# Dense count blocks stored to DRAM and reloaded in four pieces, with per-piece semaphores and a new store schedule

A Trainium2 kernel in raw Bass, reviewed for correctness before it was run.

## The reference

~~~python
import numpy as np
import jax
import jax.numpy as jnp
def _softmax(x, axis=-1):
    return jax.nn.softmax(x, axis=axis)
def _gelu(x):
    return jax.nn.gelu(x, approximate=True)
def _silu(x):
    return jax.nn.silu(x)
def _sigmoid(x):
    return jax.nn.sigmoid(x)
def _layernorm(x, axis=-1, eps=1e-05):
    m = jnp.mean(x, axis=axis, keepdims=True)
    v = jnp.var(x, axis=axis, keepdims=True)
    return (x - m) / jnp.sqrt(v + eps)
def _scatter_add(tgt, idx, src, axis=0):
    return tgt.at[idx].add(src)
def _segment_sum(src, seg, n):
    return jax.ops.segment_sum(src, seg, n)
kernel_name = 'mk_gnn_resnorm_d1_gnn_r16_9d0d69'
def setup_inputs(seed: int=0):
    np.random.seed(seed)
    _w = jnp.asarray
    def _rec_inputs():
        import jax
        import jax.numpy as jnp
        _gk = jax.random.key(seed)
        x = -0.0003713 + 1 * jax.random.normal(jax.random.fold_in(_gk, 1), (6250, 256), jnp.float32)
        src = jax.random.randint(jax.random.fold_in(_gk, 2), (100000,), 0, 6250, jnp.int32)
        dst = jax.random.randint(jax.random.fold_in(_gk, 3), (100000,), 0, 6250, jnp.int32)
        _o = jnp.argsort(dst, stable=True)
        src = src[_o]
        dst = dst[_o]
        return (x, src, dst)
    x, src, dst = _rec_inputs()
    def _L0_gnn_setup():
        import jax, jax.numpy as jnp
        import numpy as np
        N_NODES = 3125
        def _gcn_layer(h_in, W, b, src, dst, norm_edge, n_nodes):
            h = h_in @ W
            msg = h[src] * norm_edge[:, None]
            agg = jax.ops.segment_sum(msg, dst, num_segments=n_nodes)
            return agg + b
        key = jax.random.key(seed)
        ks = jax.random.split(key, 8)
        n, c_in, c_out = (N_NODES, 256, 256)
        hid = 2 * c_out
        E = 50000
        x = jax.random.normal(ks[0], (n, c_in), dtype=jnp.float32)
        edge_index = jax.random.randint(ks[1], (2, E), 0, n, dtype=jnp.int64)
        def glorot(k, fan_in, fan_out):
            s = jnp.sqrt(6.0 / (fan_in + fan_out)).astype(jnp.float32)
            return jax.random.uniform(k, (fan_in, fan_out), jnp.float32, -s, s)
        return {'x': x, 'edge_index': edge_index, 'W1': glorot(ks[2], c_in, hid), 'b1': jnp.zeros((hid,), jnp.float32), 'W2': glorot(ks[3], hid, hid), 'b2': jnp.zeros((hid,), jnp.float32), 'W3': glorot(ks[4], hid, c_out), 'b3': jnp.zeros((c_out,), jnp.float32)}
    _L0_gnn_all = _L0_gnn_setup()
    _L0_gnn_in = {k: v for k, v in _L0_gnn_all.items() if k in ('W1', 'b1', 'W2', 'b2', 'W3', 'b3')}
    del _L0_gnn_all
    return {'x': x, 'src': src, 'dst': dst, 'L0_gnn_W1': _L0_gnn_in['W1'], 'L0_gnn_b1': _L0_gnn_in['b1'], 'L0_gnn_W2': _L0_gnn_in['W2'], 'L0_gnn_b2': _L0_gnn_in['b2'], 'L0_gnn_W3': _L0_gnn_in['W3'], 'L0_gnn_b3': _L0_gnn_in['b3']}
def reference(x, src, dst, L0_gnn_W1, L0_gnn_b1, L0_gnn_W2, L0_gnn_b2, L0_gnn_W3, L0_gnn_b3):
    import jax
    import jax.numpy as jnp
    def _L0_gnn_ref(x, edge_index, W1, b1, W2, b2, W3, b3):
        import jax, jax.numpy as jnp
        import numpy as np
        N_NODES = 3125
        def _gcn_layer(h_in, W, b, src, dst, norm_edge, n_nodes):
            h = h_in @ W
            msg = h[src] * norm_edge[:, None]
            agg = jax.ops.segment_sum(msg, dst, num_segments=n_nodes)
            return agg + b
        n = x.shape[0]
        loops = jnp.arange(n, dtype=edge_index.dtype)
        src = jnp.concatenate([edge_index[0], loops])
        dst = jnp.concatenate([edge_index[1], loops])
        deg = jax.ops.segment_sum(jnp.ones_like(dst, dtype=x.dtype), dst, num_segments=n)
        dinv = jnp.where(deg > 0, jax.lax.rsqrt(deg), 0.0)
        norm_edge = dinv[src] * dinv[dst]
        h = x
        for W, b in ((W1, b1), (W2, b2), (W3, b3)):
            h = jax.nn.relu(_gcn_layer(h, W, b, src, dst, norm_edge, n))
        return h
    edge_index = jnp.stack([src, dst])
    x = _layernorm(x + _L0_gnn_ref(x, edge_index, L0_gnn_W1, L0_gnn_b1, L0_gnn_W2, L0_gnn_b2, L0_gnn_W3, L0_gnn_b3), axis=-1)
    return x
_drawn_inputs = setup_inputs
def setup_inputs(seed=0):
    import zlib
    import numpy as np
    out = dict(_drawn_inputs(seed))
    spreads = {'L0_gnn_b1': (0.0, 0.267), 'L0_gnn_b2': (0.0, 0.1), 'L0_gnn_b3': (0.0, 0.1)}
    factors = {'L0_gnn_W1': 8.0}
    for name, (base, spread) in spreads.items():
        noise = np.random.default_rng([zlib.crc32(name.encode()), seed]).standard_normal(out[name].shape)
        drawn = base * np.exp(spread * noise) if base else spread * noise
        out[name] = jnp.asarray(drawn.astype(out[name].dtype))
    for name, factor in factors.items():
        out[name] = (out[name] * factor).astype(out[name].dtype)
    return out
~~~

## The kernel before

This version passed the check below.

Parts that the change does not touch are left out, as marked.

~~~python
from contextlib import ExitStack
import concourse.bass as bass
from concourse import mybir
from concourse.alu_op_type import AluOpType as ALU
F32 = mybir.dt.float32
BF16 = mybir.dt.bfloat16
I32 = mybir.dt.int32
ACT = mybir.ActivationFunctionType
AX = mybir.AxisListType
P = 128
SLOTS = 18
FRONT = 9
GROUPS = [range(0, 1), range(1, 3), range(3, 6), range(6, 9), range(9, 12), range(12, 15), range(15, 18)]
SURE = 16
ORDER = [*range(0, SURE - 1), *range(SURE, SLOTS), SURE - 1]
HOT_DVE = 32
HOT_ACT = 4
HALF = 64
SIDE = 4
HOT = HOT_DVE + HOT_ACT
LAST_PLACES = [(1, 2, 4), (3, 5, 5), (5, 9, 12)]
BIG = 1 << 20
DENSE = 24
QUAD = 4
PARTS = 3
NONE = 255
PAIRS = 8
LN_EPS = 1e-5
def gnn_program(nc, x, src, dst, W1, b1, W2, b2, W3, b3, out):
    N, C = x.shape
    E = src.shape[0]
    HID = W1.shape[1]
    T = -(-N // P)
    LAST = N - (T - 1) * P
    CH = -(-E // P)
    RA = -(-CH // P)
    COLS = RA * P
    WHOLE = E // P
    REST = E - WHOLE * P
    SWEEP = -(-CH // SLOTS)
    HALVES = 2 * T
    LATE = (T - 1) * P
    KC, KH = C // P, HID // P
    WIDTH = [C, HID, C]
    HSTEPS = -(-CH // (2 * HOT))
    XG = 7
    XSTEPS = T // XG
    GATHER = T - DENSE
    CHUNKS = DENSE * P // (P * QUAD)
    SPAN = P * QUAD // HALF
    PER_HALF = HALF // QUAD
    QUADS = T * QUAD
    BUILT_FROM = 5
    OVER = 2 * DENSE - (T - BUILT_FROM)
    SHIFTS = [64, 32, 16, 8, 4, 2, 1]
    X_BY = [(0, 1), (0, 2), (1, 1), (0, 3), (1, 2), (0, 4), (1, 3)]
    assert len(X_BY) == XSTEPS
    assert SWEEP * SLOTS <= COLS and CH + SLOTS <= COLS and 2 * HSTEPS * HOT <= COLS
    assert XG * XSTEPS == T and 1 < REST and 0 < LAST < P
    assert CHUNKS * SPAN == 2 * DENSE and T < HALF and (QUAD - 1) * HALF + T <= NONE and DENSE % 2 == 0
    assert COLS > CH + 1 and 2 * PAIRS == PER_HALF and 2 * CHUNKS == 3 * PAIRS // 2 and OVER == 4 and (T - BUILT_FROM) % 4 == 0 and GATHER == DENSE + 1
    ctx = ExitStack()
    with ctx:
        def sb(name, shape, dt=F32):
            return ctx.enter_context(nc.sbuf_tensor(name, shape, dt))
        def sem(name):
            return ctx.enter_context(nc.semaphore(name))
        table = [nc.dram_tensor(f"table{i}", (T * P, w), F32).ap() for i, w in enumerate(WIDTH)]
        places = nc.dram_tensor("places", (SLOTS, P), I32).ap()
        keys = nc.dram_tensor("keys", (COLS, P), I32).ap()
        built = nc.dram_tensor("built", (DENSE * P, T * P), BF16).ap()
# ... lines 72 to 91 left out
        HOT_WORDS = (HALF + HALVES) * HOT_DVE // 2
# ... lines 93 to 96 left out
        hot_l = works[:, at_l:at_l + PER_HALF * P // 2].bitcast(BF16).rearrange("p (b j) -> p b j", j=P)
        blocks = [works[:, 0:T * P // 2].bitcast(BF16).rearrange("p (h d) -> p h d", d=P),
                  rows_flat[:, SLOTS * C:SLOTS * C + T * P // 2].bitcast(BF16).rearrange("p (h d) -> p h d", d=P)]
        mask_words = sel[0:HALF, :, :].rearrange("p a b -> p (a b)")[:, 2 * P:2 * P + 2 * SPAN * P]
# ... lines 101 to 135 left out
        key_rows = sb("key_rows", [P, 2, CHUNKS], I32)
        bits = sb("bits", [P, len(SHIFTS), CHUNKS], I32)
        root = sb("root", [P, T])
        dinv = sb("dinv", [P, T])
# ... lines 140 to 166 left out
        xs = parts[:, :, :, :].rearrange("p t i c -> p (t i c)")[:, 0:2 * T * C].bitcast(F32).rearrange(
            "p (t c) -> p t c", c=C)
        making = [parts[:, :, :, :].rearrange("p t i c -> p (t i c)")[:, 2 * T * C + b * T * P:2 * T * C + (b + 1) * T * P].rearrange(
            "p (h d) -> p h d", d=P) for b in range(2)]
        assert 2 * T * C + 2 * T * P == T * PARTS * C and OVER * PARTS * C < 2 * T * C
        idx = sb("idx", [P, SLOTS], I32)
        acc = sb("acc", [P, HID])
# ... lines 174 to 184 left out
        ps_acc = ctx.enter_context(nc.psum_tensor("ps_acc", [P, HID], F32))
        ps_T = ctx.enter_context(nc.psum_tensor("ps_T", [P, HID], F32))
        ps_h = ctx.enter_context(nc.psum_tensor("ps_h", [P, 512], F32))
        ps_o = ctx.enter_context(nc.psum_tensor("ps_o", [P, HID], F32))
        ps_e = [ctx.enter_context(nc.psum_tensor(f"ps_e{i}", [P, 512], F32)) for i in range(2)]
        ps_d = ctx.enter_context(nc.psum_tensor("ps_d", [P, 512], F32))
        ps_l = ctx.enter_context(nc.psum_tensor("ps_l", [P, 512], F32))
# ... lines 192 to 246 left out
        back_ready = sem("back_ready")
        landed = [sem(f"landed{g}") for g in range(len(GROUPS))]
        opened = sem("opened")
        front_used = sem("front_used")
# ... lines 251 to 271 left out
        chunk_sums = sem("chunk_sums")
        firsts_done = sem("firsts_done")
        keys_made = sem("keys_made")
        keys_out = sem("keys_out")
        key_rows_done = sem("key_rows_done")
        kw_in = sem("kw_in")
        key_ready = sem("key_ready")
        key_turned = sem("key_turned")
        key_kept = sem("key_kept")
        hots_ready = sem("hots_ready")
        pair_built = sem("pair_built")
        pair_kept = sem("pair_kept")
        tile_stored = sem("tile_stored")
        split_step = sem("split_step")
        o_split = sem("o_split")
        part_ready = sem("part_ready")
        blocks_in = [sem(f"blocks_in{b}") for b in range(2)]
        dense_done = sem("dense_done")
        dense_taken = sem("dense_taken")
        own_d_in = sem("own_d_in")
        res_d_in = sem("res_d_in")
        acc_d_used = sem("acc_d_used")
        y_d_ready = sem("y_d_ready")
        y3_d_free = sem("y3_d_free")
        y_d_stored = sem("y_d_stored")
        block = ctx.enter_context(nc.Block())
        def nth(phase, t):
            return phase * T + t
        def nth_window(phase, t, per, w):
            return (phase * T + t) * per + w
        def of_gather(t):
            return 2 * t - 1
        def of_dense(j):
            return 2 * j + 2
        @block.sync
        def _(sp):
            def edge_loads(to, of, shift, edges_in):
                cut = [(RA - 1) * P * P + shift, WHOLE * P + shift]
                q = WHOLE - (RA - 1) * P
                sp.dma_start(to[:, 0:RA - 1, :],
                             of[shift:cut[0]].rearrange("(a q p) -> q a p", q=P, p=P)).then_inc(edges_in, 16)
                sp.dma_start(to[0:q, RA - 1, :],
                             of[cut[0]:cut[1]].rearrange("(q p) -> q p", p=P)).then_inc(edges_in, 16)
                sp.dma_start(to[q:q + 1, RA - 1, 0:REST - shift],
                             of[cut[1]:E].rearrange("(q p) -> q p", q=1)).then_inc(edges_in, 16)
            sp.sem_inc(made_free, 1)
            sp.sem_inc(y3_free, 1)
            sp.sem_inc(y3_d_free, 1)
            sp.sem_inc(tile_stored, 32)
            sp.wait_ge(cleared, 1)
            edge_loads(raw_dst, dst, 0, dst_in)
            sp.wait_ge(cleared, 2)
            edge_loads(raw_src, src, 0, src_in)
            sp.wait_ge(cleared, 3)
            edge_loads(raw_next, dst, 1, next_in)
            sp.wait_ge(cleared, 4)
            for g in range(XSTEPS):
                lo_t, hi_t = g * XG, (g + 1) * XG
                n = hi_t - lo_t - (g == XSTEPS - 1)
                sp.dma_start(xs[:, lo_t:lo_t + n, :],
                             x[lo_t * P:(lo_t + n) * P, :].rearrange("(t p) c -> p t c", p=P)).then_inc(x_in, 16)
            sp.dma_start(xs[0:LAST, T - 1, :], x[(T - 1) * P:N, :]).then_inc(x_in, 16)
            sp.wait_ge(place_done, 1)
            sp.dma_start(places[:, :], place[:, :]).then_inc(place_out, 16)
            sp.wait_ge(place_out, 16)
            sp.dma_start(src_wide, places.rearrange("(a k) p -> a k p", a=1).broadcast_to([P, SLOTS, P])).then_inc(wide_in, 16)
# ... lines 338 to 343 left out
                             xs[:, g * XG:(g + 1) * XG, :]).then_inc(table0_out, 16)
            def phases(per):
                for phase in range(3):
                    width = WIDTH[phase]
                    if phase == 0:
                        sp.wait_ge(table0_out, 16 * XSTEPS)
                    else:
                        sp.wait_ge(stored, 16 * T * phase)
                    def own_rows(t):
                        sp.wait_ge(acc_used, nth(phase, t) + 1)
                        sp.dma_start(acc[:, 0:width], table[phase][bass.ds(t * P, P), :]).then_inc(own_in, 16)
                    def store(t):
                        sp.wait_ge(made_ready, nth(phase, t) + 1)
                        w = WIDTH[phase + 1]
                        sp.dma_start(table[phase + 1][bass.ds(t * P, P), :], made[:, 0:w]).then_inc(stored, 16)
                        sp.wait_ge(stored, 16 * nth(phase, t) + 16)
                        sp.sem_inc(made_free, 1)
                    def store_built(j, of):
                        sp.wait_ge(pair_kept, 2 * PAIRS * (j + 1) + 2)
                        sp.dma_start(built[bass.ds(j * P, P), :], making[of].rearrange("p h d -> p (h d)")).then_inc(tile_stored, 16)
                    def residual(t, n, before):
                        if before is not None:
                            sp.wait_ge(y_step, 2 * before + 1)
                        sp.dma_start(res[0:n, :], x[bass.ds(t * P, n), :]).then_inc(res_in, 16)
                    def result(t, n):
                        sp.wait_ge(y_ready, t + 1)
                        sp.dma_start(out[bass.ds(t * P, n), :], y3[0:n, :]).then_inc(y_stored, 16)
                        sp.wait_ge(y_stored, 16 * t + 16)
                        sp.sem_inc(y3_free, 1)
                    def dense_rows(j, n, first=False):
                        if not first:
                            sp.wait_ge(acc_d_used, j)
                        sp.dma_start(acc_d, table[2][bass.ds((GATHER + j) * P, P), :]).then_inc(own_d_in, 16)
                        if not first:
                            sp.wait_ge(y_step, 2 * of_dense(j - 1) + 1)
                        sp.dma_start(res_d[0:n, :], x[bass.ds((GATHER + j) * P, n), :]).then_inc(res_d_in, 16)
                    def dense_result(j, n):
                        sp.wait_ge(y_d_ready, j + 1)
                        sp.dma_start(out[bass.ds((GATHER + j) * P, n), :], y3_d[0:n, :]).then_inc(y_d_stored, 16)
                        sp.wait_ge(y_d_stored, 16 * j + 16)
                        sp.sem_inc(y3_d_free, 1)
                    def rows_and_store(t):
                        own_rows(t)
                        store(t - 1)
                    own_rows(0)
                    if phase < 2 and per > 1:
                        with sp.Fori(1, T) as t:
                            rows_and_store(t)
                        store(T - 1)
                    elif phase == 0:
                        with sp.Fori(1, BUILT_FROM) as t:
                            rows_and_store(t)
                        with sp.Fori(0, (T - BUILT_FROM) // 4) as i:
                            for b in range(4):
                                rows_and_store(BUILT_FROM + 4 * i + b)
                                if b % 2 == 1:
                                    store_built(2 * i + b // 2, b // 2)
                        store(T - 1)
                    elif phase == 1:
                        for b in range(OVER):
                            rows_and_store(1 + b)
                            if b % 2 == 1:
                                store_built(DENSE - OVER // 2 + b // 2, b // 2)
                        with sp.Fori(OVER + 1, T) as t:
                            rows_and_store(t)
                        store(T - 1)
                    elif per > 1:
                        residual(0, P, None)
                        with sp.Fori(1, T - 1) as t:
                            own_rows(t)
                            residual(t, P, t - 1)
                            result(t - 1, P)
                        own_rows(T - 1)
                        residual(T - 1, LAST, T - 2)
                        result(T - 2, P)
                        result(T - 1, LAST)
                    else:
                        residual(0, P, None)
                        own_rows(1)
                        residual(1, P, 0)
                        dense_rows(0, P, True)
# ... lines 425 to 432 left out
                        residual(GATHER - 1, P, of_gather(GATHER - 2))
                        dense_rows(DENSE - 1, LAST)
                        result(GATHER - 2, P)
                        dense_result(DENSE - 2, P)
                        result(GATHER - 1, P)
                        dense_result(DENSE - 1, LAST)
                sp.wait_ge(stored, 16 * 2 * T)
                if per > 1:
                    sp.wait_ge(y_stored, 16 * T)
                else:
                    sp.wait_ge(y_stored, 16 * GATHER)
                    sp.wait_ge(y_d_stored, 16 * DENSE)
            sp.wait_ge(control_done, 1)
            general = sp.value_load(general_i[0:1, 0:1], min_val=0, max_val=1)
# ... lines 447 to 451 left out
        def _(pool):
# ... lines 453 to 477 left out
            def window(phase, v, need, nodes=T * P):
                pool.wait_ge(front_idx, v + 1)
                pool.sem_inc(pool_step, 1)
                if need is None:
                    gather(phase, 0, nodes)
# ... lines 483 to 486 left out
                pool.wait_ge(back_idx, v + 1)
                pool.sem_inc(pool_step, 1)
                for k in range(FRONT, SLOTS):
                    if need is None or k < SURE:
# ... lines 491 to 501 left out
            def one_window():
                for phase in range(3):
                    if phase == 0:
                        pool.wait_ge(table0_out, 16 * XSTEPS)
                        pool.sem_inc(pool_step, 1)
                    else:
                        pool.wait_ge(stored, 16 * (T * phase - 1))
                        pool.sem_inc(pool_step, 1)
                        window(phase, nth(phase, 0), None, LATE)
                        pool.wait_ge(stored, 16 * T * phase)
                        pool.sem_inc(pool_step, 1)
                    with pool.Fori(1, T if phase < 2 else GATHER) as t:
                        need = pool.value_load(need_i[0:1, bass.ds(t, 1)], min_val=0, max_val=99)
                        window(phase, nth(phase, t), need)
            def sweeps():
                for phase in range(3):
                    if phase == 0:
                        pool.wait_ge(table0_out, 16 * XSTEPS)
                    else:
                        pool.wait_ge(stored, 16 * T * phase)
                    pool.sem_inc(pool_step, 1)
                    if phase == 0:
                        with pool.Fori(1, SWEEP) as w:
# ... lines 525 to 535 left out
        def _(v_):
# ... lines 537 to 571 left out
            with v_.Fori(0, HSTEPS) as i:
                for b in range(2):
                    v_.wait_ge(hot_used, 2 * i + b + 1)
                    c0 = (2 * i + b) * HOT
                    def aside(of, wide):
                        return of[:, bass.ds(c0, HOT_DVE)].rearrange("p (k c) -> p k c", c=SIDE).unsqueeze(2).broadcast_to(
                            [P, HOT_DVE // SIDE, wide, SIDE])
                    v.tensor_tensor(hot_v[b][:, :, 0:HALF, :],
# ... lines 580 to 625 left out
            def prepare(n, t, base, part):
# ... lines 627 to 630 left out
                k = part * FRONT
                v.tensor_copy(idx[:, k:k + FRONT], srcT[:, bass.ds(base + k, FRONT)]).then_inc((front_idx, back_idx)[part], 1)
                v.scalar_tensor_tensor(sel[:, k:k + FRONT, :],
                                       numbers.unsqueeze(1).broadcast_to([P, FRONT, P]),
                                       firsts[:, bass.ds(t, 1)],
                                       dstT[:, bass.ds(base + k, FRONT)].unsqueeze(2).broadcast_to([P, FRONT, P]),
                                       ALU.add, ALU.is_equal).then_inc((front_ready, back_ready)[part], 1)
            v.tensor_scalar(tile_i[:, :], srcT[:, 0:SLOTS], P.bit_length() - 1, None, ALU.arith_shift_right)
# ... lines 639 to 649 left out
            for g, group in enumerate(GROUPS):
                if group[0] < FRONT:
                    v_.wait_ge(landed[g], 16 * len(group))
            v.tensor_tensor(rows[:, 0:FRONT, 0:C], rows[:, 0:FRONT, 0:C],
                            src_dinv[:, 0:FRONT].unsqueeze(2).broadcast_to([P, FRONT, C]), ALU.mult).then_inc(front_scaled, 1)
# ... lines 655 to 703 left out
            def normalize(acc_, t, used, used_to, res_, res_in_, n, seq, y3_, y3_free_, ready):
                v.scalar_tensor_tensor(y1[:, :], acc_, dinv[:, bass.ds(t, 1)], b3b[:, :], ALU.mult, ALU.add).then_inc(used, 1)
                v_.wait_ge(used, used_to)
                v_.wait_ge(res_in_, 16 * (n + 1))
                v.scalar_tensor_tensor(y2[:, :], y1[:, :], 0.0, res_, ALU.max, ALU.add).then_inc(y_step, 1)
                v_.wait_ge(y_step, 2 * seq + 1)
                v.bn_stats(stats[:, :], y2[:, :]).then_inc(y_step, 1)
                v_.wait_ge(y_step, 2 * seq + 2)
                v_.sem_inc(dve_step, 1)
                v.bn_aggr(mv[:, :], stats[:, :]).then_inc(var_ready, 1)
                v_.wait_ge(sd_ready, seq + 1)
                v.reciprocal(rstd[:, :], sd[:, :]).then_inc(var_ready, 1)
                v_.wait_ge(var_ready, 2 * seq + 2)
                v_.wait_ge(y3_free_, n + 1)
                v.tensor_scalar(y3_, y2[:, :], mv[:, 0:1], rstd[:, 0:1], ALU.subtract, ALU.mult).then_inc(ready, 1)
            def finish(t, taken, seq):
                v_.wait_ge(sum_taken, taken)
                normalize(acc[:, 0:C], t, acc_used, nth(2, t) + 2, res[:, :], res_in, t, seq, y3[:, :], y3_free, y_ready)
            def take_dense(j, into):
                v_.wait_ge(dense_done, j + 1)
                v_.wait_ge(own_d_in, 16 * (j + 1))
                v.tensor_tensor(acc_d, ps_dense[into], acc_d, ALU.add).then_inc(dense_taken, 1)
            def finish_dense(j, seq):
                v_.wait_ge(dense_taken, j + 3)
                normalize(acc_d, GATHER + j, acc_d_used, j + 1, res_d, res_d_in, j, seq, y3_d, y3_d_free, y_d_ready)
            def split(t):
                v_.wait_ge(made_ready, nth(1, t) + 1)
                top, mid, low = (parts[:, bass.ds(t, 1), i, :].rearrange("p a c -> p (a c)") for i in range(PARTS))
                v.tensor_scalar(top, ps_o[:, 0:C], dinv[:, bass.ds(t, 1)], None, ALU.mult).then_inc(split_step, 1)
                v_.wait_ge(split_step, 2 * t + 1)
                v.scalar_tensor_tensor(ps_split, ps_o[:, 0:C], dinv[:, bass.ds(t, 1)], top,
                                       ALU.mult, ALU.subtract).then_inc(o_split, 1)
                v_.wait_ge(o_split, t + 2)
                v.tensor_copy(mid, ps_split).then_inc(split_step, 1)
                v_.wait_ge(split_step, 2 * t + 2)
                v.tensor_tensor(low, ps_split, mid, ALU.subtract).then_inc(part_ready, 1)
            def shift_words():
# ... lines 741 to 753 left out
            def one_hots(i):
                v_.wait_ge(pair_built, PAIRS * i + 1)
                at = bass.ds(i * PER_HALF, PER_HALF)
                v.tensor_tensor(hot_j, j_numbers.unsqueeze(1).broadcast_to([P, PER_HALF, QUADS]),
                                lo[:, at].unsqueeze(2).broadcast_to([P, PER_HALF, QUADS]), ALU.is_equal)
                v.tensor_tensor(hot_l, numbers.unsqueeze(1).broadcast_to([P, PER_HALF, P]),
                                hi[:, at].unsqueeze(2).broadcast_to([P, PER_HALF, P]), ALU.is_equal).then_inc(hots_ready, 1)
            def base_of(t):
                return v_.value_load(base_i[0:1, bass.ds(t, 1)], min_val=0, max_val=CH - 1)
            def one_window():
                def steady(phase, t, hots=None):
# ... lines 765 to 784 left out
                steady(0, 4)
                v_.wait_ge(key_kept, len(key_banks))
                with v_.Fori(BUILT_FROM, T) as t:
                    steady(0, t, t - BUILT_FROM)
                to_next(0)
                steady(1, 1, T - BUILT_FROM)
                with v_.Fori(2, OVER + 1) as t:
                    steady(1, t, T - BUILT_FROM - 1 + t)
                    split(t - 2)
                with v_.Fori(OVER + 1, T) as t:
                    steady(1, t)
                    split(t - 2)
# ... lines 797 to 800 left out
                finish(0, nth(2, 0) + 2, 0)
                def pair(t, into):
                    steady(2, t)
                    take_dense(t - 2, into)
                    finish(t - 1, nth(2, t) + 1, of_gather(t - 1))
                    finish_dense(t - 2, of_dense(t - 2))
                with v_.Fori(0, DENSE // 2 - 1) as i:
                    for into in range(2):
                        pair(2 * i + into + 2, into)
                pair(GATHER - 1, 0)
                n = nth(2, GATHER)
                take_sum(2, n - 1, n - 1, True)
                take_dense(DENSE - 1, 1)
                finish(GATHER - 1, n + 1, of_gather(GATHER - 1))
                finish_dense(DENSE - 1, of_dense(DENSE - 1))
            def sweeps():
                def tile_sweep(phase, t, prepared=False):
# ... lines 818 to 840 left out
        def _(act):
# ... lines 842 to 857 left out
            with act.Fori(0, HSTEPS) as i:
                for b in range(2):
                    act.wait_ge(hot_used, 2 * i + b + 1)
                    act.sem_inc(act_step, 1)
                    c0 = (2 * i + b) * HOT + HOT_DVE
                    for c in range(HOT_ACT):
                        nc.scalar.activation(away[:, b, c, 0:HALF], steps_f[:, 0:HALF], ACT.Abs, bias=lo[:, bass.ds(c0 + c, 1)], scale=-1.0)
                        last = nc.scalar.activation(away[:, b, c, HALF:], steps_f[:, 0:HALVES], ACT.Abs,
                                                    bias=hi[:, bass.ds(c0 + c, 1)], scale=-1.0)
                    last.then_inc(away_done, 1)
                    act.wait_ge(away_done, 2 * i + b + 1)
# ... lines 869 to 883 left out
            for k in range(FRONT, SLOTS):
                for g, group in enumerate(GROUPS):
                    if k == group[0]:
                        act.wait_ge(landed[g], 16 * len(group))
                ins = nc.scalar.activation(rows[:, k, 0:C], rows[:, k, 0:C], ACT.Copy, scale=src_dinv[:, k:k + 1])
            ins.then_inc(back_scaled, 1)
            act.sem_inc(acc_used, 1)
            act.sem_inc(pair_kept, 2)
            act.wait_ge(weights_in, 16 * 6)
            def scale(phase, t, per):
                n = nth(phase, t)
                w = WIDTH[phase]
                act.wait_ge(sum_taken, (n + 1) * per + 1)
                act.sem_inc(act_step, 1)
                nc.scalar.activation(agg[:, 0:w], acc[:, 0:w], ACT.Copy, scale=dinv[:, bass.ds(t, 1)]).then_inc(agg_ready, 1)
                act.wait_ge(agg_ready, n + 1)
                act.sem_inc(acc_used, 1)
            def relu_T(ps, bias, m):
                nc.scalar.activation(hT[:, m * P:(m + 1) * P], ps, ACT.Relu,
                                     bias=bias[:, m:m + 1]).then_inc(hT_ready, 1)
            def tile(phase, t, per, built_half=None, at_end=False):
# ... lines 905 to 925 left out
                act.wait_ge(o_done, n + 1)
                act.wait_ge(made_free, n + 1)
                act.sem_inc(act_step, 1)
                nc.scalar.activation(made[:, 0:w], ps_o[:, 0:w], ACT.Copy, scale=dinv[:, bass.ds(t, 1)]).then_inc(made_ready, 1)
                if at_end:
                    keep(0, PAIRS)
            def keep_keys():
                for i, bank in enumerate(key_banks):
                    act.wait_ge(key_turned, i + 1)
                    for c in range(PAIRS // 2):
                        to, at = divmod(i * PAIRS // 2 + c, CHUNKS)
                        ins = nc.scalar.activation((lo, hi)[to][:, at * P:(at + 1) * P], bank[:, c * P:(c + 1) * P], ACT.Copy)
                    ins.then_inc(key_kept, 1)
            def keep_pairs(i, j, of, part, gs):
                for g in gs:
                    act.wait_ge(pair_built, PAIRS * i + g + 2)
                    if g == 0 and part == 0:
                        act.wait_ge(tile_stored, 16 * (j + 1))
                        act.sem_inc(act_step, 1)
                    at = part * HALF + 2 * QUAD * g
                    nc.scalar.activation(making[of][:, :, at:at + 2 * QUAD].rearrange("p h (b d) -> p h b d", b=2),
                                         built_banks[g % 2][:, 0:2 * QUADS].rearrange("p (b h d) -> p h b d", b=2, d=QUAD),
                                         ACT.Copy).then_inc(pair_kept, 1)
            def load_blocks(j, into):
                act.dma_start(blocks[into].rearrange("p h d -> p (h d)"), built[bass.ds(j * P, P), :]).then_inc(blocks_in[into], 16)
            def deviation(t):
                act.wait_ge(var_ready, 2 * t + 1)
                nc.scalar.activation(sd[:, :], mv[:, 1:2], ACT.Sqrt, bias=eps[:, 0:1]).then_inc(sd_ready, 1)
            def one_window():
                with act.Fori(0, 3) as t:
                    tile(0, t, 1)
                keep_keys()
                tile(0, 3, 1)
                def four(i, first, phase):
                    for b in range(4):
                        tile(phase, first + b, 1, (4 * i + b, 2 * i + b // 2, b // 2, b % 2),
                             isinstance(i, int) and phase == 0 and b == 3)
                FOURS = (T - BUILT_FROM) // 4
                with act.Fori(0, FOURS - 1) as i:
                    four(i, BUILT_FROM - 1 + 4 * i, 0)
                four(FOURS - 1, T - 5, 0)
                tile(0, T - 1, 1)
                four(FOURS, 0, 1)
                with act.Fori(OVER, T) as t:
                    tile(1, t, 1)
                act.wait_ge(tile_stored, 16 * (DENSE + 2))
                load_blocks(0, 0)
                load_blocks(1, 1)
                deviation(0)
                def two(j, more):
                    for into in range(2):
                        if more:
                            act.wait_ge(dense_done, j + into + 1)
                            load_blocks(j + into + 2, into)
                        deviation(of_gather(j + into + 1))
                        deviation(of_dense(j + into))
                with act.Fori(0, DENSE // 2 - 1) as i:
                    two(2 * i, True)
                two(DENSE - 2, False)
            def sweeps():
                for phase in range(2):
                    with act.Fori(0, T) as t:
                        tile(phase, t, SWEEP)
                with act.Fori(0, T) as t:
                    deviation(t)
            act.wait_ge(control_done, 1)
            general = act.value_load(general_i[0:1, 0:1], min_val=0, max_val=1)
            with act.If(general == 0):
                one_window()
            with act.Else():
                sweeps()
        @block.tensor
        def _(pe):
            mm = nc.tensor.matmul
            pe.sem_inc(hot_used, 2)
            pe.sem_inc(front_used, 1)
            pe.sem_inc(sum_taken, 1)
            pe.sem_inc(pair_built, 1)
            pe.sem_inc(o_split, 1)
            pe.sem_inc(dense_taken, 2)
            pe.wait_ge(ident_done, 1)
            def turn_edges(of, floated, turned_, kept, blocks):
                pe.wait_ge(floated, 1)
                for a in blocks:
                    if a >= 2:
                        pe.wait_ge(kept, a - 1)
                    nc.tensor.transpose(ps_e[a % 2][:, 0:P], of[:, a * P:(a + 1) * P], ident[:, :]).then_inc(turned_, 1)
            turn_edges(dst_f, dst_float, edge_turned, edge_kept, range(RA))
            pe.wait_ge(edge_kept, RA)
# ... lines 1015 to 1055 left out
            def slots(phase, n, ks, first, need=None, beside=None):
                w = WIDTH[phase]
                for k in ks:
                    if beside is not None:
                        beside(k)
                    for g, s in enumerate(GROUPS):
                        if k == next(o for o in ORDER if o in s):
                            pe.wait_ge(landed[g], 16 * len(s) * (n + 1))
                    if k == 0:
                        pe.wait_ge(front_ready, n + 1)
# ... lines 1066 to 1105 left out
            def turn_keys():
                pe.wait_ge(key_ready, 1)
                for i in range(2 * CHUNKS):
                    bank, at = divmod(i, PAIRS // 2)
                    of, c = divmod(i, CHUNKS)
                    if at == 0 and bank == 2:
                        pe.wait_ge(key_kept, 1)
                    ins = nc.tensor.transpose(key_banks[bank][:, at * P:(at + 1) * P],
                                              key_f[:, c, :] if of == 0 else kw_f[:, c, P:2 * P], ident[:, :])
                    if at == PAIRS // 2 - 1:
                        ins.then_inc(key_turned, 1)
            def build(i, g):
                if g == 0:
                    pe.wait_ge(hots_ready, i + 1)
                pe.wait_ge(pair_kept, PAIRS * i + g + 1)
                for b in range(2):
                    ins = mm(built_banks[g % 2][:, b * QUADS:(b + 1) * QUADS], hot_l[:, 2 * g + b, :], hot_j[:, 2 * g + b, :],
                             start=True, stop=True)
                ins.then_inc(pair_built, 1)
            def dense(i, into, hs):
                j = 2 * i + into
                for h in hs:
                    if h == 0:
                        pe.wait_ge(blocks_in[into], 16 * (i + 1))
                        pe.wait_ge(dense_taken, j + 1)
                    counts_of = blocks[into][:, h, :]
                    for i in range(PARTS):
                        ins = mm(ps_dense[into], counts_of, parts[:, h, i, :], start=(h == 0 and i == 0),
                                 stop=(h == T - 1 and i == PARTS - 1))
                    if h == T - 1:
                        ins.then_inc(dense_done, 1)
            def one_window():
                def steady(phase, t, places, beside=None):
                    n = nth(phase, t)
                    need = pe.value_load(need_i[0:1, bass.ds(t, 1)], min_val=0, max_val=99)
                    at = pe.value_load(slot0_i[0:1, bass.ds(t, 1)], min_val=0, max_val=SLOTS - 1)
                    first = rows_of[phase][:, bass.ds(at, 1), 0:WIDTH[phase]].rearrange("p a w -> p (a w)")
                    at_turn, at_hidden, at_product = places
                    slots(phase, n, ORDER[0:at_turn], first, None, beside)
                    if phase < 2:
                        turn(phase, t - 1)
                    slots(phase, n, ORDER[at_turn:at_hidden], None, need, beside)
                    if phase == 0:
                        hidden(t - 1)
                    slots(phase, n, ORDER[at_hidden:at_product], None, need, beside)
                    if phase < 2:
                        product(phase, t - 1, phase == 1)
                    slots(phase, n, ORDER[at_product:], None, need, beside)
                def building(i, start=1):
# ... lines 1155 to 1158 left out
                    return beside
                def with_dense(i, into):
                    def beside(k):
                        at = ORDER.index(k)
                        dense(i, into, range(at * T // SLOTS, (at + 1) * T // SLOTS))
                    return beside
                def first_window(phase):
# ... lines 1166 to 1170 left out
                PLACES = [(5, 9, 12), (5, 9, SLOTS)]
# ... lines 1172 to 1179 left out
                steady(0, 4, PLACES[0])
                with pe.Fori(BUILT_FROM, T - 1) as t:
                    steady(0, t, PLACES[0], building(t - BUILT_FROM))
                steady(0, T - 1, LAST_PLACES[0], building(T - 1 - BUILT_FROM, LAST_PLACES[0][2] + 1))
                turn(0, T - 1)
                hidden(T - 1)
                product(0, T - 1)
                first_window(1)
                with pe.Fori(1, OVER + 1) as t:
                    steady(1, t, PLACES[1], building(T - BUILT_FROM - 1 + t))
                with pe.Fori(OVER + 1, T - 1) as t:
                    steady(1, t, PLACES[1])
                steady(1, T - 1, LAST_PLACES[1])
# ... lines 1193 to 1195 left out
                pe.wait_ge(part_ready, T)
                with pe.Fori(0, DENSE // 2) as i:
                    for into in range(2):
                        steady(2, 2 * i + into + 1, LAST_PLACES[2], with_dense(i, into))
            def sweeps():
                def rest(phase, t, w0):
# ... lines 1202 to 1222 left out
_INS = ['x', 'src', 'dst', 'L0_gnn_W1', 'L0_gnn_b1', 'L0_gnn_W2', 'L0_gnn_b2', 'L0_gnn_W3', 'L0_gnn_b3']
def kernel(**inputs):
# ... lines 1225 to 1230 left out
    for name in _INS:
        a = _np.ascontiguousarray(inputs[name])
        arrays[f"in_{name}_dram"] = a
        args.append(nc.dram_tensor(f"in_{name}_dram", a.shape, _mybir.dt.from_np(a.dtype), kind="ExternalInput").ap())
    out = nc.dram_tensor("out_0_dram", inputs["x"].shape, _mybir.dt.float32, kind="ExternalOutput").ap()
# ... lines 1236 to 1239 left out
~~~

## The change

The built count blocks used to go to DRAM and come back as one large DMA per tile, holding up smaller transfers on the queue and delaying the next block load until the whole dense product was done. The change cuts each block into four pieces along its 49 source tiles. Sync interleaves the piece stores with the layer's own row loads and stores. Scalar reloads each piece as soon as TensorE has finished with the same piece of the previous block, signalled by `dense_piece`.

~~~diff
--- before.py
+++ after.py
@@ -24,8 +24,9 @@
 QUAD = 4
 PARTS = 3
 NONE = 255
 PAIRS = 8
+PIECES = [(0, 13), (13, 25), (25, 37), (37, 49)]
 LN_EPS = 1e-5
 def gnn_program(nc, x, src, dst, W1, b1, W2, b2, W3, b3, out):
     N, C = x.shape
     E = src.shape[0]
@@ -285,9 +286,9 @@
         split_step = sem("split_step")
         o_split = sem("o_split")
         part_ready = sem("part_ready")
         blocks_in = [sem(f"blocks_in{b}") for b in range(2)]
-        dense_done = sem("dense_done")
+        dense_piece = sem("dense_piece")
         dense_taken = sem("dense_taken")
         own_d_in = sem("own_d_in")
         res_d_in = sem("res_d_in")
         acc_d_used = sem("acc_d_used")
@@ -316,9 +317,9 @@
                              of[cut[1]:E].rearrange("(q p) -> q p", q=1)).then_inc(edges_in, 16)
             sp.sem_inc(made_free, 1)
             sp.sem_inc(y3_free, 1)
             sp.sem_inc(y3_d_free, 1)
-            sp.sem_inc(tile_stored, 32)
+            sp.sem_inc(tile_stored, 2 * 16 * len(PIECES))
             sp.wait_ge(cleared, 1)
             edge_loads(raw_dst, dst, 0, dst_in)
             sp.wait_ge(cleared, 2)
             edge_loads(raw_src, src, 0, src_in)
@@ -357,11 +358,13 @@
                         w = WIDTH[phase + 1]
                         sp.dma_start(table[phase + 1][bass.ds(t * P, P), :], made[:, 0:w]).then_inc(stored, 16)
                         sp.wait_ge(stored, 16 * nth(phase, t) + 16)
                         sp.sem_inc(made_free, 1)
-                    def store_built(j, of):
+                    def store_built(j, of, piece):
                         sp.wait_ge(pair_kept, 2 * PAIRS * (j + 1) + 2)
-                        sp.dma_start(built[bass.ds(j * P, P), :], making[of].rearrange("p h d -> p (h d)")).then_inc(tile_stored, 16)
+                        lo_h, hi_h = PIECES[piece]
+                        sp.dma_start(built[bass.ds(j * P, P), lo_h * P:hi_h * P],
+                                     making[of][:, lo_h:hi_h, :].rearrange("p h d -> p (h d)")).then_inc(tile_stored, 16)
                     def residual(t, n, before):
                         if before is not None:
                             sp.wait_ge(y_step, 2 * before + 1)
                         sp.dma_start(res[0:n, :], x[bass.ds(t * P, n), :]).then_inc(res_in, 16)
@@ -381,31 +384,35 @@
                         sp.wait_ge(y_d_ready, j + 1)
                         sp.dma_start(out[bass.ds((GATHER + j) * P, n), :], y3_d[0:n, :]).then_inc(y_d_stored, 16)
                         sp.wait_ge(y_d_stored, 16 * j + 16)
                         sp.sem_inc(y3_d_free, 1)
-                    def rows_and_store(t):
+                    def rows_and_store(t, *pieces):
                         own_rows(t)
+                        if pieces:
+                            store_built(pieces[0], pieces[1], pieces[2])
                         store(t - 1)
+                        if pieces:
+                            store_built(pieces[0], pieces[1], pieces[2] + 1)
                     own_rows(0)
                     if phase < 2 and per > 1:
                         with sp.Fori(1, T) as t:
                             rows_and_store(t)
                         store(T - 1)
                     elif phase == 0:
                         with sp.Fori(1, BUILT_FROM) as t:
                             rows_and_store(t)
-                        with sp.Fori(0, (T - BUILT_FROM) // 4) as i:
+                        rows_and_store(BUILT_FROM)
+                        rows_and_store(BUILT_FROM + 1)
+                        with sp.Fori(0, (T - BUILT_FROM) // 4 - 1) as i:
                             for b in range(4):
-                                rows_and_store(BUILT_FROM + 4 * i + b)
-                                if b % 2 == 1:
-                                    store_built(2 * i + b // 2, b // 2)
+                                rows_and_store(BUILT_FROM + 4 * i + b + 2, 2 * i + b // 2, b // 2, b % 2 * 2)
+                        for b in range(2):
+                            rows_and_store(T - 2 + b, DENSE - OVER // 2 - 2, 0, b * 2)
                         store(T - 1)
                     elif phase == 1:
-                        for b in range(OVER):
-                            rows_and_store(1 + b)
-                            if b % 2 == 1:
-                                store_built(DENSE - OVER // 2 + b // 2, b // 2)
-                        with sp.Fori(OVER + 1, T) as t:
+                        for b in range(OVER + 2):
+                            rows_and_store(1 + b, DENSE - OVER // 2 - 1 + b // 2, 1 - b // 2 % 2, b % 2 * 2)
+                        with sp.Fori(OVER + 3, T) as t:
                             rows_and_store(t)
                         store(T - 1)
                     elif per > 1:
                         residual(0, P, None)
@@ -719,9 +726,9 @@
             def finish(t, taken, seq):
                 v_.wait_ge(sum_taken, taken)
                 normalize(acc[:, 0:C], t, acc_used, nth(2, t) + 2, res[:, :], res_in, t, seq, y3[:, :], y3_free, y_ready)
             def take_dense(j, into):
-                v_.wait_ge(dense_done, j + 1)
+                v_.wait_ge(dense_piece, len(PIECES) * (j + 1))
                 v_.wait_ge(own_d_in, 16 * (j + 1))
                 v.tensor_tensor(acc_d, ps_dense[into], acc_d, ALU.add).then_inc(dense_taken, 1)
             def finish_dense(j, seq):
                 v_.wait_ge(dense_taken, j + 3)
@@ -939,16 +946,18 @@
             def keep_pairs(i, j, of, part, gs):
                 for g in gs:
                     act.wait_ge(pair_built, PAIRS * i + g + 2)
                     if g == 0 and part == 0:
-                        act.wait_ge(tile_stored, 16 * (j + 1))
+                        act.wait_ge(tile_stored, 16 * len(PIECES) * (j + 1))
                         act.sem_inc(act_step, 1)
                     at = part * HALF + 2 * QUAD * g
                     nc.scalar.activation(making[of][:, :, at:at + 2 * QUAD].rearrange("p h (b d) -> p h b d", b=2),
                                          built_banks[g % 2][:, 0:2 * QUADS].rearrange("p (b h d) -> p h b d", b=2, d=QUAD),
                                          ACT.Copy).then_inc(pair_kept, 1)
-            def load_blocks(j, into):
-                act.dma_start(blocks[into].rearrange("p h d -> p (h d)"), built[bass.ds(j * P, P), :]).then_inc(blocks_in[into], 16)
+            def load_blocks(j, into, piece):
+                lo_h, hi_h = PIECES[piece]
+                act.dma_start(blocks[into][:, lo_h:hi_h, :].rearrange("p h d -> p (h d)"),
+                              built[bass.ds(j * P, P), lo_h * P:hi_h * P]).then_inc(blocks_in[into], 16)
             def deviation(t):
                 act.wait_ge(var_ready, 2 * t + 1)
                 nc.scalar.activation(sd[:, :], mv[:, 1:2], ACT.Sqrt, bias=eps[:, 0:1]).then_inc(sd_ready, 1)
             def one_window():
@@ -967,17 +976,19 @@
                 tile(0, T - 1, 1)
                 four(FOURS, 0, 1)
                 with act.Fori(OVER, T) as t:
                     tile(1, t, 1)
-                act.wait_ge(tile_stored, 16 * (DENSE + 2))
-                load_blocks(0, 0)
-                load_blocks(1, 1)
+                act.wait_ge(tile_stored, 16 * len(PIECES) * (DENSE + 2))
+                for into in range(2):
+                    for piece in range(len(PIECES)):
+                        load_blocks(into, into, piece)
                 deviation(0)
                 def two(j, more):
                     for into in range(2):
-                        if more:
-                            act.wait_ge(dense_done, j + into + 1)
-                            load_blocks(j + into + 2, into)
+                        for piece in range(len(PIECES)):
+                            if more:
+                                act.wait_ge(dense_piece, len(PIECES) * (j + into) + piece + 1)
+                                load_blocks(j + into + 2, into, piece)
                         deviation(of_gather(j + into + 1))
                         deviation(of_dense(j + into))
                 with act.Fori(0, DENSE // 2 - 1) as i:
                     two(2 * i, True)
@@ -1125,16 +1136,16 @@
             def dense(i, into, hs):
                 j = 2 * i + into
                 for h in hs:
                     if h == 0:
-                        pe.wait_ge(blocks_in[into], 16 * (i + 1))
+                        pe.wait_ge(blocks_in[into], 16 * len(PIECES) * (i + 1))
                         pe.wait_ge(dense_taken, j + 1)
                     counts_of = blocks[into][:, h, :]
                     for i in range(PARTS):
                         ins = mm(ps_dense[into], counts_of, parts[:, h, i, :], start=(h == 0 and i == 0),
                                  stop=(h == T - 1 and i == PARTS - 1))
-                    if h == T - 1:
-                        ins.then_inc(dense_done, 1)
+                    if h in [hi_h - 1 for _, hi_h in PIECES]:
+                        ins.then_inc(dense_piece, 1)
             def one_window():
                 def steady(phase, t, places, beside=None):
                     n = nth(phase, t)
                     need = pe.value_load(need_i[0:1, bass.ds(t, 1)], min_val=0, max_val=99)
~~~

## The check

The check is the build for the chip, then a run in the instruction-level simulator with its race detector on. The run must end, and the outputs must be finite and agree with the reference within bounds. The ways it can end:

A. it passes
B. a data race: two accesses to the same memory (SBUF, PSUM or DRAM) that nothing orders, a PSUM bank conflict among them
C. a semaphore race: a wait that different increments can meet, or an increment or clear that is not ordered with a wait and can change what the wait sees
D. deadlock or hang: instructions wait on each other for ever, whether the build finds the cycle, the simulator stops, or the run times out
E. NaN or inf turns up in an output or on the way
F. wrong values: finite, but they differ from the reference by more than the check allows
G. a read of memory that was never written or still holds another tile's data, or an access out of bounds
H. the build refuses the kernel: no space, an operand or instruction that the hardware rules do not allow, or a check of the builder such as low-precision accumulation
I. the chip stops the program with an error

## The review, before the run

Numbers: T = 49, DENSE = 24, GATHER = 25, BUILT_FROM = 5, OVER = 4. `PIECES` covers 0..49 without gap or overlap.

**Store schedule.**
- Phase 0 runs t = 1..4, 5, 6, then 7..46 (ten trips of four), then 47, 48.
- The ten trips store j = 0..19, pieces (0,1) then (2,3), with `of = b // 2`, the parity of j. The tail stores j = 20 with `of` 0.
- Phase 1 runs t = 1..6 with j = 21, 22, 23. `1 - b // 2 % 2` gives `of` = 1, 0, 1, matching the buffers ACT fills. The loop then covers 7..48.
- That makes 96 stores, each piece once.

**`tile_stored` counts.** It starts at 128 and gains 64 per tile. ACT's wait `16 * len(PIECES) * (j + 1)` therefore needs tiles 0..j-2, the previous occupants of `making[of]`. The final wait is 64 * 26 = 1664 = 128 + 64 * 24, so every DRAM write precedes the first reload.

**Deadlock, since the slack shrank.**
- ACT keeps half i in its tile i + 4, counting phase 1 onward from 48. Tile j is complete in ACT tile 2j + 5.
- SP first stores j at t = 2j + 7, ahead of `store(t - 1)`. Its `pair_kept` wait concerns ACT tile t - 2, whose `store` SP has already passed. The `at_end` keep of half 43 is also inside ACT tile 47, ahead of phase 1.
- In reverse, ACT tile 2j + 4 waits for the last piece of j - 2. SP issues that at t = 2j + 4, after `store(2j + 3)`.
- This needs only `acc_used` and `made_ready` from ACT tile 2j + 3, already past. No cycle. The phase crossing works too: j = 22 needs j = 20, finished after `store(47)`; j = 23 needs j = 21, finished after phase 1 `store(1)`.

**`tile_stored` order: least trusted.** Pieces of consecutive tiles can be in flight together on one semaphore. SP may issue j = 1 piece 0 after `own_rows(9)` without waiting for j = 0 piece 3, while ACT waits for 192. The Trainium skill's DMA page warns that such counts can mix and that completion is not FIFO.

The earlier version already depended on queue order here. Its shown code has no direct wait between the stores of j = 22, 23 from `making` and `split(32)` onward overwriting those bytes. Only later DMAs on the same queue, such as the `store` DMAs, link them. That version passed, so the detector evidently honours same-queue order. Under that order the first four piece completions belong to j = 0, and the reads finish before reuse.

**Overlay.** The later stores at t = 3..6 of phase 1 still precede `store(31)`, hence `split(32)`, the first write into the `making` part of `parts`.

**Reloads.**
- `dense_piece` rises at h = 12, 24, 36, 48, on the last matmul of that h, four per tile. All 49 values of h occur once through `with_dense`.
- ACT's wait `4 * tile + piece + 1` orders the overwrite of that byte range after its readers. The fourth wait equals the old `dense_done` wait, so no new dependence arises.
- TensorE waits `blocks_in[into]` for 64 * (i + 1). Next-round loads cannot start before this round's first `dense_piece`, so that total is unambiguous.
- The inner `for i in range(PARTS)` shadows i, but i is needed only at h == 0, before the shadowing.
- DVE waits `4 * (j + 1)`, the complete accumulation. `ps_dense` reuse stays under `dense_taken`.

**Shapes and build.** The slices are contiguous along `(h d)`: 13 or 12 times 128 bf16 per partition, over 128 partitions. Row indices stay at or below 23 * 128. No shown use of `dense_done` remains. `sem_inc` of 128 is larger than before, but no shown rule forbids it. The sweep path uses none of these semaphores beyond the initial increment.

**Numerics.** The same bf16 counts and matmul order are used, so values are unchanged.

Chances: A 82%, B 4%, C 6%, D 2%, E 0.5%, F 1%, G 0.5%, H 3.5%, I 0.5%.

Forecast: A

## The result

The version failed with a semaphore race.

~~~text
SemaphoreRace: Activation (I-3201) waits for semaphore $191 tile_stored >= 192, which can be met by SP (I-229) (incremented it to 176), SP (I-247) (incremented it to 192) and also by SP (I-229) (incremented it to 176), SP (I-271) (incremented it to 208): on hardware the wait may pass after either.
~~~

## The repair

A later version passed the same check. Against the failing version:

~~~diff
--- before.py
+++ after.py
@@ -276,19 +276,19 @@
         keys_out = sem("keys_out")
         key_rows_done = sem("key_rows_done")
         kw_in = sem("kw_in")
         key_ready = sem("key_ready")
         key_turned = sem("key_turned")
         key_kept = sem("key_kept")
         hots_ready = sem("hots_ready")
         pair_built = sem("pair_built")
         pair_kept = sem("pair_kept")
-        tile_stored = sem("tile_stored")
+        tile_stored = [sem(f"tile_stored{b}") for b in range(2)]
         split_step = sem("split_step")
         o_split = sem("o_split")
         part_ready = sem("part_ready")
         blocks_in = [sem(f"blocks_in{b}") for b in range(2)]
         dense_piece = sem("dense_piece")
         dense_taken = sem("dense_taken")
         own_d_in = sem("own_d_in")
         res_d_in = sem("res_d_in")
         acc_d_used = sem("acc_d_used")
@@ -312,19 +312,20 @@
                 sp.dma_start(to[:, 0:RA - 1, :],
                              of[shift:cut[0]].rearrange("(a q p) -> q a p", q=P, p=P)).then_inc(edges_in, 16)
                 sp.dma_start(to[0:q, RA - 1, :],
                              of[cut[0]:cut[1]].rearrange("(q p) -> q p", p=P)).then_inc(edges_in, 16)
                 sp.dma_start(to[q:q + 1, RA - 1, 0:REST - shift],
                              of[cut[1]:E].rearrange("(q p) -> q p", q=1)).then_inc(edges_in, 16)
             sp.sem_inc(made_free, 1)
             sp.sem_inc(y3_free, 1)
             sp.sem_inc(y3_d_free, 1)
-            sp.sem_inc(tile_stored, 2 * 16 * len(PIECES))
+            for of in range(2):
+                sp.sem_inc(tile_stored[of], 16 * len(PIECES))
             sp.wait_ge(cleared, 1)
             edge_loads(raw_dst, dst, 0, dst_in)
             sp.wait_ge(cleared, 2)
             edge_loads(raw_src, src, 0, src_in)
             sp.wait_ge(cleared, 3)
             edge_loads(raw_next, dst, 1, next_in)
             sp.wait_ge(cleared, 4)
             for g in range(XSTEPS):
                 lo_t, hi_t = g * XG, (g + 1) * XG
@@ -357,19 +358,19 @@
                         sp.wait_ge(made_ready, nth(phase, t) + 1)
                         w = WIDTH[phase + 1]
                         sp.dma_start(table[phase + 1][bass.ds(t * P, P), :], made[:, 0:w]).then_inc(stored, 16)
                         sp.wait_ge(stored, 16 * nth(phase, t) + 16)
                         sp.sem_inc(made_free, 1)
                     def store_built(j, of, piece):
                         sp.wait_ge(pair_kept, 2 * PAIRS * (j + 1) + 2)
                         lo_h, hi_h = PIECES[piece]
                         sp.dma_start(built[bass.ds(j * P, P), lo_h * P:hi_h * P],
-                                     making[of][:, lo_h:hi_h, :].rearrange("p h d -> p (h d)")).then_inc(tile_stored, 16)
+                                     making[of][:, lo_h:hi_h, :].rearrange("p h d -> p (h d)")).then_inc(tile_stored[of], 16)
                     def residual(t, n, before):
                         if before is not None:
                             sp.wait_ge(y_step, 2 * before + 1)
                         sp.dma_start(res[0:n, :], x[bass.ds(t * P, n), :]).then_inc(res_in, 16)
                     def result(t, n):
                         sp.wait_ge(y_ready, t + 1)
                         sp.dma_start(out[bass.ds(t * P, n), :], y3[0:n, :]).then_inc(y_stored, 16)
                         sp.wait_ge(y_stored, 16 * t + 16)
                         sp.sem_inc(y3_free, 1)
@@ -937,23 +938,23 @@
                 if at_end:
                     keep(0, PAIRS)
             def keep_keys():
                 for i, bank in enumerate(key_banks):
                     act.wait_ge(key_turned, i + 1)
                     for c in range(PAIRS // 2):
                         to, at = divmod(i * PAIRS // 2 + c, CHUNKS)
                         ins = nc.scalar.activation((lo, hi)[to][:, at * P:(at + 1) * P], bank[:, c * P:(c + 1) * P], ACT.Copy)
                     ins.then_inc(key_kept, 1)
-            def keep_pairs(i, j, of, part, gs):
+            def keep_pairs(i, turn, of, part, gs):
                 for g in gs:
                     act.wait_ge(pair_built, PAIRS * i + g + 2)
                     if g == 0 and part == 0:
-                        act.wait_ge(tile_stored, 16 * len(PIECES) * (j + 1))
+                        act.wait_ge(tile_stored[of], 16 * len(PIECES) * (turn + 1))
                         act.sem_inc(act_step, 1)
                     at = part * HALF + 2 * QUAD * g
                     nc.scalar.activation(making[of][:, :, at:at + 2 * QUAD].rearrange("p h (b d) -> p h b d", b=2),
                                          built_banks[g % 2][:, 0:2 * QUADS].rearrange("p (b h d) -> p h b d", b=2, d=QUAD),
                                          ACT.Copy).then_inc(pair_kept, 1)
             def load_blocks(j, into, piece):
                 lo_h, hi_h = PIECES[piece]
                 act.dma_start(blocks[into][:, lo_h:hi_h, :].rearrange("p h d -> p (h d)"),
                               built[bass.ds(j * P, P), lo_h * P:hi_h * P]).then_inc(blocks_in[into], 16)
@@ -961,29 +962,30 @@
                 act.wait_ge(var_ready, 2 * t + 1)
                 nc.scalar.activation(sd[:, :], mv[:, 1:2], ACT.Sqrt, bias=eps[:, 0:1]).then_inc(sd_ready, 1)
             def one_window():
                 with act.Fori(0, 3) as t:
                     tile(0, t, 1)
                 keep_keys()
                 tile(0, 3, 1)
                 def four(i, first, phase):
                     for b in range(4):
-                        tile(phase, first + b, 1, (4 * i + b, 2 * i + b // 2, b // 2, b % 2),
+                        tile(phase, first + b, 1, (4 * i + b, i, b // 2, b % 2),
                              isinstance(i, int) and phase == 0 and b == 3)
                 FOURS = (T - BUILT_FROM) // 4
                 with act.Fori(0, FOURS - 1) as i:
                     four(i, BUILT_FROM - 1 + 4 * i, 0)
                 four(FOURS - 1, T - 5, 0)
                 tile(0, T - 1, 1)
                 four(FOURS, 0, 1)
                 with act.Fori(OVER, T) as t:
                     tile(1, t, 1)
-                act.wait_ge(tile_stored, 16 * len(PIECES) * (DENSE + 2))
+                for of in range(2):
+                    act.wait_ge(tile_stored[of], 16 * len(PIECES) * (DENSE // 2 + 1))
                 for into in range(2):
                     for piece in range(len(PIECES)):
                         load_blocks(into, into, piece)
                 deviation(0)
                 def two(j, more):
                     for into in range(2):
                         for piece in range(len(PIECES)):
                             if more:
                                 act.wait_ge(dense_piece, len(PIECES) * (j + into) + piece + 1)
~~~

## Why

**The fault.** All pieces of both `making` buffers count on one semaphore: `making[of][:, lo_h:hi_h, :].rearrange("p h d -> p (h d)")).then_inc(tile_stored, 16)`. ACT reads that count as if the first increments to arrive had to be the oldest ones: `act.wait_ge(tile_stored, 16 * len(PIECES) * (j + 1))`.

**The arithmetic.** `sp.sem_inc(tile_stored, 2 * 16 * len(PIECES))` starts the count at 128.

- In the first trip of SP's four-tile loop, t = 7 stores pieces 0 and 1 of tile 0. The count becomes 144, then 160.
- t = 8 stores pieces 2 and 3 of tile 0. The count becomes 176, then 192.
- t = 9 starts tile 1, whose piece 0 brings 208.

By these values I-229 is tile 0 piece 2, I-247 is tile 0 piece 3, and I-271 is tile 1 piece 0. The wait for 192 is 64 * 3, so it belongs to j = 2, which is about to overwrite `making[0]`.

**Why a second set meets it.** Between I-247 and I-271 SP runs only `own_rows(9)`, which waits on `acc_used` and issues a load without waiting for that load, and then the `pair_kept` wait inside `store_built`. That wait needs 34, which is complete once ACT has kept tile 1, before ACT starts tile 2. Nothing shown waits for I-247 to finish, so both stores can be in flight. From 176, either one's 16 gives 192. With I-271 alone, as the message counts it, ACT would pass while piece 3 of tile 0 is still outstanding.

I-229 stands in both sets. Between it and I-247 comes `store(7)`, whose `sp.wait_ge(stored, 16 * nth(phase, t) + 16)` waits for a later DMA on the same queue.

The earlier version had such a wait between any two increments that mattered. After `store_built(0, 0)` at t = 6, both `store(6)` and `store(7)` were waited for before `store_built(1, 1)`. Within a phase, the new interleaving places the last piece of one tile after `store(t - 1)`, and the first piece of the next tile before the following `store`. That removes the separation.

**The repair.** `tile_stored = [sem(f"tile_stored{b}") for b in range(2)]` gives each buffer its own count, starting at 64, and the store increments `tile_stored[of]`. The wait becomes `16 * len(PIECES) * (turn + 1)`.

For j = 2, turn is 1 and the wait is 128 = 64 + 4 * 16, which is tile 0 exactly. The next increment of `tile_stored[0]` is tile 2 piece 0. SP issues that only after the `pair_kept` increments ACT makes once this wait has passed, so no other increment can fill the count.

The argument in `four` becomes `i`, because j = 2 * i + b // 2 with `of` = b // 2 makes `i` the buffer's turn. The final wait is 64 * 13 = 832 = 64 + 12 * 64 on each semaphore, which is all 24 tiles.

This cures the ambiguity rather than hiding it. Every repair line serves the split; the rename of `j` to `turn` follows from it.

**Not settled.** The evidence does not state the detector's rule for ordering same-queue increments. That the `stored` waits protected the earlier version fits both runs and the message, but it is an inference. Part of ACT's `tile` is left out, so only the message shows that SP can reach I-271 before ACT's wait is met.

## On a chip

It can do harm on a chip: the Trainium skill's page "DMA: Bandwidth & Descriptors" says that with two DMAs in flight on one semaphore, early engine completions of the later one can fill the count before the earlier one has landed, and reports stale data from this on trn2. Here ACT could write tile 2's counts into `making[0]` while piece 3 of tile 0 is still being read, and so put wrong counts into `built`. That consequence follows from the code and the page; no chip run is shown.

## The review in hindsight

The review found the place. It called `tile_stored` least trusted, wrote that SP may issue "j = 1 piece 0 after `own_rows(9)` without waiting for j = 0 piece 3, while ACT waits for 192", and cited the rule against it. It then closed the doubt with this step: "That version passed, so the detector evidently honours same-queue order. Under that order the first four piece completions belong to j = 0". It gave C 6%.

The step generalised from a different situation. The evidence it used, the stores of j = 22 and 23 against `split(32)`, has `store` DMAs between, each followed by `sp.wait_ge(stored, ...)`. That shows at most that waiting for a later DMA covers an earlier one. It says nothing about two increments that are both in flight.

The check was in the diff. Listing SP's instructions between consecutive increments shows at least two completed `store` waits between tiles in the old order, and, within a phase, none between piece 3 of one tile and piece 0 of the next in the new order. Subtracting one tile-0 piece and adding one tile-1 piece also gives 192.

The piece schedule it worked out, and its counts for `dense_piece` and `blocks_in`, agree with the repaired version, which keeps them.

## What to carry to other kernels

When one DMA is split into pieces or moved in the issue order, list for each threshold every increment that can be in flight when the wait runs, and see whether another subset reaches the same sum. For a wait on a count that several DMAs raise, check whether a DMA beyond those it counts can be issued before the wait has passed and before the counted ones are known to have completed. In the repair, one semaphore per buffer excludes this, because the buffer's next store is issued only after the wait has passed. A clean run of the earlier version does not prove queue order: first look for completed waits that stood between its increments.
